# A change to a kernel

A Trainium2 kernel in raw Bass for eight cores. Each change is traced through the code before it is run; then its result is given, and at the end why.

## The inputs

The reference program's inputs, by name, type and shape, before any split over the cores:

~~~text
dense_ctx: float32 [512, 16]
ids: int32 [512, 64]
tbl_0: float32 [12500, 16]
tbl_1: float32 [1000, 16]
tbl_2: float32 [1000, 16]
tbl_3: float32 [125000, 16]
tbl_4: float32 [12500, 16]
tbl_5: float32 [1250, 16]
tbl_6: float32 [12500, 16]
tbl_7: float32 [125000, 16]
tbl_8: float32 [1000, 16]
tbl_9: float32 [1250, 16]
tbl_10: float32 [125000, 16]
tbl_11: float32 [12500, 16]
tbl_12: float32 [1250, 16]
tbl_13: float32 [125000, 16]
tbl_14: float32 [1250, 16]
tbl_15: float32 [1000, 16]
tbl_16: float32 [1250, 16]
tbl_17: float32 [1250, 16]
tbl_18: float32 [12500, 16]
tbl_19: float32 [1000, 16]
tbl_20: float32 [12500, 16]
tbl_21: float32 [12500, 16]
tbl_22: float32 [12500, 16]
tbl_23: float32 [125000, 16]
tbl_24: float32 [1250, 16]
tbl_25: float32 [12500, 16]
tbl_26: float32 [125000, 16]
tbl_27: float32 [1000, 16]
tbl_28: float32 [1250, 16]
tbl_29: float32 [1000, 16]
tbl_30: float32 [125000, 16]
tbl_31: float32 [1250, 16]
tbl_32: float32 [125000, 16]
tbl_33: float32 [12500, 16]
tbl_34: float32 [125000, 16]
tbl_35: float32 [1000, 16]
tbl_36: float32 [1250, 16]
tbl_37: float32 [1000, 16]
tbl_38: float32 [12500, 16]
tbl_39: float32 [12500, 16]
tbl_40: float32 [1250, 16]
tbl_41: float32 [125000, 16]
tbl_42: float32 [125000, 16]
tbl_43: float32 [12500, 16]
tbl_44: float32 [1250, 16]
tbl_45: float32 [1000, 16]
tbl_46: float32 [12500, 16]
tbl_47: float32 [125000, 16]
tbl_48: float32 [12500, 16]
tbl_49: float32 [1000, 16]
tbl_50: float32 [125000, 16]
tbl_51: float32 [12500, 16]
tbl_52: float32 [12500, 16]
tbl_53: float32 [1000, 16]
tbl_54: float32 [12500, 16]
tbl_55: float32 [1250, 16]
tbl_56: float32 [1000, 16]
tbl_57: float32 [1000, 16]
tbl_58: float32 [1000, 16]
tbl_59: float32 [1250, 16]
tbl_60: float32 [12500, 16]
tbl_61: float32 [1250, 16]
tbl_62: float32 [1250, 16]
tbl_63: float32 [1000, 16]
W_top1: float32 [400, 512]
b_top1: float32 [512]
W_top2: float32 [512, 256]
b_top2: float32 [256]
W_top3: float32 [256, 1]
L0_rec_W0: float32 [4096, 128]
L0_rec_W1: float32 [8192, 128]
L0_rec_W2: float32 [8192, 128]
~~~

## The kernel

This version passes the check below. Parts that the changes do not touch are left out, as marked.

~~~python
from contextlib import ExitStack
import numpy as np
import concourse.bass as bass
from concourse import mybir
ALU = mybir.AluOpType
ACT = mybir.ActivationFunctionType
AX = mybir.AxisListType
F32 = mybir.dt.float32
F32R = mybir.dt.float32r
I32 = mybir.dt.int32
CORES = 8
P = 128
B = 512
S = B // CORES
F = 64
D = 16
N = 128
TS = P // D
TILES = S // TS
H1, H2 = 512, 256
BLOCK = 32
GROUPS = [[0], [1], [2, 3], [4, 5], [6, 7]]
NG = len(GROUPS)
GROUP_OF = {t: g for g, tiles in enumerate(GROUPS) for t in tiles}
WIDE = max(len(tiles) for tiles in GROUPS) * P
WIDTH = [len(tiles) * P for tiles in GROUPS]
LOOKUPS = [len(tiles) * TS // 2 for tiles in GROUPS]
LOOKUP0 = [sum(LOOKUPS[:g]) for g in range(NG)]
TURN = 4
NT0 = BLOCK // 2 + 1
WARMUP = 9
TURN_LEAD = 2
TURNED = [1, 2, 3, 4, 8, 12, 16]
ZBUFS = 9
ZHBUFS = 4
SPLIT = [
# ... lines 37 to 42 left out
POOL_PRODUCTS = [[] for _ in GROUPS]
SPLITS = [(g, n) for g in range(NG) for n in SPLIT[g]]
SPLIT_INDEX = {gn: e for e, gn in enumerate(SPLITS)}
Z_INDEX = {}
for g in range(NG):
    for n in range(NT0):
        Z_INDEX[g, n] = sum((n in POOL_PRODUCTS[g]) == (m in POOL_PRODUCTS[h]) for h, m in Z_INDEX)
POOL_Z = [sum(len(POOL_PRODUCTS[h]) for h in range(g)) for g in range(NG + 1)]
DVE_Z = [g * NT0 - POOL_Z[g] for g in range(NG + 1)]
QUAD = 4
QUADS = F // QUAD
SLOTS = TILES * QUADS
YBANKS = 5
TMPS = 4
ROLES = [
    "DDFPPDPVPDPPDVPD",
    "FPDPPVPDPDPVPDPD",
    "FDPDPVPDPDPDPDPD",
    "FDPDPVPDPDPDPDPD",
    "FDPDPVPDPDPDPDPD",
    "FDPDPVPDPDPDPDPD",
    "FDPDPDQDPDQDQDDD",
    "FPDPDQQDQQQDDDDD",
]
ROLE = "".join(ROLES)
FIRST_D = [t * QUADS + ROLES[t].index("D") for t in range(TILES)]
ADD_LAG = 3
CHUNKS = 8
CH = F // CHUNKS
AHEAD = 3
WHOLE_QUADS = 11
EARLY = -1
HIGH_AT = [-1, 0, 1, 3, 4, 6, 8, 9]
LOW_AT = [1, 3, 13, 15, 17, 7, 9, 11]
HIGH_ORDER = sorted(range(CHUNKS), key=lambda c: HIGH_AT[c])
LOW_ORDER = sorted(range(CHUNKS), key=lambda c: LOW_AT[c])
HIGH0_AFTER = 0
BASE1_AT = 0
W0_SUM_AT = 8
def spread(g, head, tail):
    first, last = GROUPS[g - 1][0] * QUADS + head, (GROUPS[g - 1][-1] + 1) * QUADS - tail
    return [first + j * (last - first) // (STEPS - 1) for j in range(STEPS)]
LO_LAG, L0_LAG = 2, 5
STEPS = NT0 + L0_LAG
HEAD = [None, 5, 1, 5, 0]
TAIL = [None, 5, 5, 5, 5]
STEP_SLOT = [None] + [spread(g, HEAD[g], TAIL[g]) for g in range(1, NG)]
POOL_LEAD = 2
POOL_PRODUCTS_AT = {}
for g in range(1, NG):
    for n in POOL_PRODUCTS[g]:
        POOL_PRODUCTS_AT.setdefault(STEP_SLOT[g][n] - POOL_LEAD, []).append((g, n))
W0_HI_SLOT, W0_LO_SLOT = 22, 25
HALVES = 5
HALVES_SLOT = [None] + [GROUPS[g][0] * QUADS - HALVES for g in range(1, NG)]
XT_AT = [None, 4, 1, 5, 0]
XT_SLOT = [None] + [GROUPS[g - 1][0] * QUADS + XT_AT[g] for g in range(1, NG)]
FOLD_FROM = [5] * (TILES - 1) + [3]
H1_SLOT = [10] * (TILES - 1) + [8]
G_SLOT = [15] * (TILES - 1) + [11]
BD_SLOT = [12] * (TILES - 2) + [2, 2]
SH = S // 2
LIN1_BANK = [None, 3, 4, 0]
LIN1_SLOT = {SLOTS - 2: 1, SLOTS - 1: 2}
G_LAST_BANK = [1, 2]
NARROW = SLOTS - 2
L2_FROM = 122
L2_STEP = 11
L2_SECOND = F // 2
COLS = P // SH
LATE_LOOKUPS = [(2, k) for k in range(LOOKUPS[2])]
LOOKUP_FROM = {3: 6, 4: 32}
LOOKUP_STEP = 2
LOOKUP_SLOT = {}
# ... lines 117 to 119 left out
EARLY_LOOKUPS = [(g, k) for g in range(2) for k in range(LOOKUPS[g])]
def acc_ops():
    ops = [(k, 0, k) for k in range(SLOTS) if ROLE[k] == "D"]
    ops += [(v_slot(k), 1, k) for k in range(SLOTS) if ROLE[k] == "V"]
    return [k for _, _, k in sorted(ops)]
def v_slot(k):
    t = k // QUADS
    return min(k + (ADD_LAG if t < TILES - 1 else 1), (t + 1) * QUADS - 1)
ACC_INDEX = {k: e for e, k in enumerate(acc_ops())}
ACT_QUADS = [k for k in range(SLOTS) if ROLE[k] != "D"]
ACT_INDEX = {k: e for e, k in enumerate(ACT_QUADS)}
SECOND = [t * QUADS + ROLES[t].index("P") for t in range(TILES)]
POOL_QUADS = [k for k in range(SLOTS) if ROLE[k] == "P" and k not in SECOND]
CHAIN = {k: 1 if k // QUADS >= TILES - 2 else sum(m // QUADS == k // QUADS and m < k for m in POOL_QUADS) % 2 for k in POOL_QUADS}
CHAIN_INDEX = {k: sum(m < k and CHAIN[m] == CHAIN[k] for m in POOL_QUADS) for k in POOL_QUADS}
SUM_QUADS = [k for k in range(SLOTS) if ROLE[k] == "Q"]
SUM_INDEX = {k: e for e, k in enumerate(SUM_QUADS)}
TMP_QUADS = [k for k in range(SLOTS) if ROLE[k] in "PVQ" and k not in SECOND]
TMP_INDEX = {k: e for e, k in enumerate(TMP_QUADS)}
CHUNKS_AT = {}
# ... lines 140 to 144 left out
TOP_SLOT, TOP_STEP = 98, 4
def accs_by(t):
    return sum(k < t * QUADS for k in ACC_INDEX)
def adds_by(t, chain):
    return sum(k < t * QUADS and CHAIN[k] == chain for k in POOL_QUADS)
def sums_by(t):
    return sum(k < t * QUADS for k in SUM_QUADS)
def acts_by(t):
    return sum(k < t * QUADS for k in ACT_QUADS)
def tower(nc, tables, ids, mask, mask2, eye, eye2, eye4, w0a, w0b, w1, w2, dense, wt1, wt1d, bt1, wt2, bt2, wt3, y):
    with ExitStack() as ctx:
        def sb(name, shape, dt=F32):
            return ctx.enter_context(nc.sbuf_tensor(name, shape, dt))
        def psum(name, shape):
            return ctx.enter_context(nc.psum_tensor(name, shape, F32))
        def sem(name):
            return ctx.enter_context(nc.semaphore(name))
# ... lines 162 to 164 left out
        ident = sb("ident", [P, P])
# ... lines 166 to 170 left out
        xa = sb("xa", [P, 2, WIDE])
        xb = sb("xb", [P, 2, WIDE])
# ... lines 173 to 193 left out
        tmp = sb("tmp", [P, TMPS, QUAD * N])
# ... lines 195 to 205 left out
        yq = psum("yq", [P, YBANKS, QUAD * N])
        l0bank = psum("l0bank", [P, 512])
        gx = psum("gx", [P, 512])
        small = psum("small", [P, 512])
        ids_in = sem("ids_in")
        idx_ready = sem("idx_ready")
        lookups_issued = sem("lookups_issued")
        warmup_ready = sem("warmup_ready")
        ones_ready = sem("ones_ready")
        looked_up = [sem(f"looked_up{g}") for g in range(NG)]
        ident_in = sem("ident_in")
        masks_in = sem("masks_in")
        w0_in = [sem("w0_in0"), sem("w0_in1"), sem("w0_in2")]
        w0_sum = [sem("w0_sum0"), sem("w0_sum1"), sem("w0_sum2")]
        w0_hi_ready = sem("w0_hi_ready")
        w0_lo_ready = sem("w0_lo_ready")
        w1_in = [sem(f"w1_in{c}") for c in range(CHUNKS)]
        w1_hi_ready = sem("w1_hi_ready")
        w1_lo_ready = sem("w1_lo_ready")
        w2_in = sem("w2_in")
        top_in = sem("top_in")
        base_act = sem("base_act")
        base1_act = sem("base1_act")
        base_dve = sem("base_dve")
        base_in = [None, None] + [sem(f"base_in{g}") for g in range(2, NG)]
        turned = sem("turned")
        z_ready = sem("z_ready")
        z_pool = sem("z_pool")
        z_used = sem("z_used")
        z_hi_ready = sem("z_hi_ready")
        z_lo_ready = sem("z_lo_ready")
        h0_whole_ready = sem("h0_whole_ready")
        h0_hi_ready = sem("h0_hi_ready")
        h0_lo_ready = sem("h0_lo_ready")
        h0_summed = sem("h0_summed")
        xt_ready = sem("xt_ready")
        xs_ready = sem("xs_ready")
        xs_hi_ready = sem("xs_hi_ready")
        xs_lo_ready = sem("xs_lo_ready")
# ... lines 245 to 268 left out
        y_out = sem("y_out")
        stage = [w2_sb[:, c * CH:(c + 1) * CH, :] for c in range(CHUNKS)]
        w0b_sb = gbuf[:].rearrange("p i s -> p (i s)")[:, 0:(NT0 - 2) * N].rearrange("p (t n) -> p t n", n=N)
        w0_flat, z_flat = w0[:].rearrange("p t n -> p (t n)"), z[:].rearrange("p b c -> p (b c)")
        wt1_sb = w0_flat[:, 0:3 * H1].rearrange("p (k f) -> p k f", f=H1)
        wt1d_sb = w0_flat[:, 3 * H1:3 * H1 + P]
        wt2_sb, wt3_sb, hid1, hid2, h2part = (
            z_flat[:, a:b].rearrange("p (k f) -> p k f", f=f) for a, b, f in
            ((0, 1024, H2), (1024, 1152, P), (1152, 1408, S), (1408, 1536, P), (1536, 1792, N)))
        wt3_sb, hid2 = wt3_sb[:, 0, :], hid2[:, 0, :]
        bt2_sb = z_flat[0:1, 1792:1792 + H2]
        W0_PARTS = [(1, 6), (6, 11), (11, NT0 - 1)]
        l0acc, xt = l0bank[:, 0:WIDE], l0bank[:, WIDE:]
        g_halves = [gx[:, 0:TS // 2 * F], small[:, 512 - TS // 2 * F:]]
        l2_out = [l0bank[:, 0:N], l0bank[:, N:2 * N]]
        g_last = [yq[:, bank, 0:TS // 2 * F] for bank in G_LAST_BANK]
        lin1_out = [gx[:, 0:S]] + [yq[:, bank, 0:S] for bank in LIN1_BANK[1:]]
        h2_out, lin2_out, y_out_bank = l0bank[:, 2 * N:2 * N + S], small[:, 512 - P:], yq[0:1, G_LAST_BANK[1], 0:S]
        sum_last = yq[:, G_LAST_BANK[0], 512 - TS:]
        dense_rows = [slice(m * BLOCK, m * BLOCK + D) for m in range(H1 // P)]
        large_loads = [(wt1_sb[:, k, :], wt1[:, k, :]) for k in range(3)] + [(wt2_sb[:, k:k + 2, :], wt2[:, k:k + 2, :]) for k in (0, 2)]
        small_loads = [(wt1d_sb[dense_rows[m], :], wt1d[:, m * P:(m + 1) * P]) for m in range(H1 // P)]
        small_loads += [(dense_t[rows, :], dense) for rows in dense_rows]
        small_loads += [(bt1_sb[:], bt1), (bt2_sb, bt2),
                       (wt3_sb[0:S, :], wt3[0:1, :].to_broadcast([S, P])), (wt3_sb[S:P, :], wt3[1:2, :].to_broadcast([S, P])),
                       (ident2[:], eye2), (ident4[:], eye4)]
        TOP_LOADED = 16 * (len(large_loads) + len(small_loads))
        block = ctx.enter_context(nc.Block())
        def raw_cols(g, rows):
            k = LOOKUP0[g]
            return raw[rows, k:k + LOOKUPS[g], :].rearrange("p k d -> p (k d)")
        def base_pieces(g):
            half, buf = WIDTH[g] // 2, g % 2
            pieces = []
            for h in range(2):
                cols, r0 = slice(h * half, (h + 1) * half), h * F
                pieces += [(xa[0:F, buf, cols], raw_cols(g, slice(r0, r0 + F))),
                           (xb[0:F, buf, cols], raw_cols(g, slice(r0, r0 + F))),
                           (xa[F:P, buf, cols], raw_cols(g, slice(r0, r0 + F))),
                           (xb[F:F + BLOCK, buf, cols], raw_cols(g, slice(r0 + BLOCK, r0 + F))),
                           (xb[F + BLOCK:P, buf, cols], raw_cols(g, slice(r0, r0 + BLOCK)))]
            return pieces
        def wait_product(engine, g, n):
            if n in POOL_PRODUCTS[g]:
                engine.wait_ge(z_pool, Z_INDEX[g, n] + 1)
            else:
                engine.wait_ge(z_ready, Z_INDEX[g, n] + 1)
        def make_product(engine, nc_engine, g, n, done):
            a, b = (0, TURN) if n == NT0 - 1 else (n // TURN, n % TURN)
            cols, zi = slice(0, WIDTH[g]), g * NT0 + n
            if n > 0 or g > 0:
                engine.wait_ge(turned, g * len(TURNED) + sum(m <= n for m in TURNED))
            if zi >= ZBUFS:
                engine.wait_ge(z_used, zi - ZBUFS + 1)
            in_a = xa_turned[:, a - 1, cols] if a else xa[:, g % 2, cols]
            in_b = xb_turned[:, b - 1, cols] if b else xb[:, g % 2, cols]
            nc_engine.tensor_tensor(z[:, zi % ZBUFS, cols], in_a, in_b, ALU.mult).then_inc(done, 1)
        def wait_base(engine, g):
            if g == 0:
                engine.wait_ge(base_act, 5)
                engine.wait_ge(base_dve, 5)
            elif g == 1:
                engine.wait_ge(base1_act, 10)
            else:
                engine.wait_ge(base_in[g], 16 * 10)
        def every_other_pair(ap, odd):
            return ap.rearrange("p (a b m) n -> p a b (m n)", b=2, m=2)[:, :, odd, :]
        def quads(sl):
            return sl.rearrange("p (m n) -> p m n", n=N)
        @block.sync
        def _(sp):
            sp.dma_start(ids_sb[:], ids).then_inc(ids_in, 16)
            for part, (a, b) in enumerate(W0_PARTS):
                if part == 2:
                    sp.wait_ge(lookups_issued, 1)
                first, last = (0 if part == 0 else a), (NT0 if b == NT0 - 1 else b)
                sp.dma_start(w0[:, first:last, :], w0a[:, first:last, :]).then_inc(w0_in[part], 16)
                sp.dma_start(w0b_sb[:, a - 1:b - 1, :], w0b[:, a - 1:b - 1, :]).then_inc(w0_in[part], 16)
                if part == 0:
                    sp.dma_start(ident[:], eye).then_inc(ident_in, 16)
            for c in range(CHUNKS):
                if c >= AHEAD:
                    sp.wait_ge(w1_in[c - AHEAD], 16)
                sp.dma_start(stage[c], w1[:, c * CH:(c + 1) * CH, :]).then_inc(w1_in[c], 16)
                if c == 0:
                    sp.dma_start(mask_sb[:], mask).then_inc(masks_in, 16)
                    sp.dma_start(half_mask[:], mask2).then_inc(masks_in, 16)
            def bring_base(g):
                sp.wait_ge(looked_up[g], 16 * LOOKUPS[g])
                sp.wait_ge(z_ready, DVE_Z[g - 1])
                if POOL_Z[g - 1] > 0:
                    sp.wait_ge(z_pool, POOL_Z[g - 1])
                sp.wait_ge(xt_ready, g - 1)
                for out, in_ in base_pieces(g):
                    sp.dma_start(out, in_).then_inc(base_in[g], 16)
            bring_base(2)
            sp.wait_ge(y_ready, WHOLE_QUADS)
            sp.wait_ge(w1_hi_ready, CHUNKS)
            sp.wait_ge(w1_lo_ready, len(LOW_ORDER))
            bring_base(3)
            for e in range(2 * CHUNKS):
                if e == W2_LATE:
                    bring_base(4)
                c = e // 2 * CH
                sp.wait_ge(y_ready, W2_SLOT + e * W2_STEP)
                sp.dma_start(every_other_pair(w2_sb[:, c:c + CH, :], e % 2), every_other_pair(w2[:, c:c + CH, :], e % 2)).then_inc(w2_in, 16)
            sp.wait_ge(z_used, NG * NT0)
            for out, in_ in small_loads:
                sp.dma_start(out, in_).then_inc(top_in, 16)
            for e, (out, in_) in enumerate(large_loads):
                sp.wait_ge(y_ready, TOP_SLOT + e * TOP_STEP)
                sp.dma_start(out, in_).then_inc(top_in, 16)
            sp.wait_ge(y_in_sbuf, 1)
            sp.dma_start(y, y_sb[:]).then_inc(y_out, 16)
            sp.wait_ge(y_out, 16)
        @block.gpsimd
        def _(pool):
            def lookup(g, k):
                col = LOOKUP0[g] + k
                nc.gpsimd.indirect_dma_start(out=raw[:, col, :], out_offset=None, in_=tables,
                                             in_offset=bass.IndirectOffsetOnAxis(ap=idx[:, col:col + 1], axis=0)
                                             ).then_inc(looked_up[g], 16)
            def block_diagonal(t):
                g = GROUP_OF[t]
                pool.wait_ge(xs_ready, g + 1)
                pool.wait_ge(xs_hi_ready, g + 1)
                if t == GROUPS[g][0]:
                    tiles = slice(t, t + len(GROUPS[g]))
                    nc.gpsimd.tensor_tensor(xs_lo[:, tiles, :], xs[:, tiles, :], xs_hi[:, tiles, :].bitcast(F32),
                                            ALU.subtract).then_inc(xs_lo_ready, 1)
                if t >= 2:
                    pool.wait_ge(g_ready, t - 1)
                pool.wait_ge(xs_lo_ready, g + 1)
                for out, in_ in ((bd_hi, xs_hi), (bd_lo, xs_lo)):
                    nc.gpsimd.tensor_tensor(out[:, t % 2], in_[:, t:t + 1, :].bitcast(F32).to_broadcast([P, TS // 2, F]),
                                            half_mask[:].unsqueeze(2).to_broadcast([P, TS // 2, F]), ALU.mult).then_inc(bd_ready, 1)
            def add(k):
                t = k // QUADS
                chain = CHAIN[k]
                pool.wait_ge(act_quad, ACT_INDEX[k] + 1)
                if CHAIN_INDEX[k] > 0:
                    pool.wait_ge(pool_add[chain], 16 * CHAIN_INDEX[k])
                nc.gpsimd.dma_start(acc_p[:, t % 2, chain, :], tmp[:, TMP_INDEX[k] % TMPS, :], accum_op=ALU.add
                                    ).then_inc(pool_add[chain], 16)
            def pool_sum_quad(k):
                acc = acc_p[:, k // QUADS % 2, 0, :]
                pool.wait_ge(act_quad, ACT_INDEX[k] + 1)
                if SUM_INDEX[k] > 0:
                    pool.wait_ge(pool_sum, SUM_INDEX[k])
                nc.gpsimd.tensor_tensor(acc, acc, tmp[:, TMP_INDEX[k] % TMPS, :], ALU.add).then_inc(pool_sum, 1)
            pool.wait_ge(ids_in, 16)
            nc.gpsimd.tensor_tensor(idx[:], ids_sb[:, 0:S // 2], ids_sb[:, S // 2:].to_broadcast([P, S // 2]), ALU.add).then_inc(idx_ready, 1)
            pool.wait_ge(idx_ready, 1)
            for n, (g, k) in enumerate(EARLY_LOOKUPS):
                if n == LOOKUPS[0]:
                    nc.gpsimd.memset(y_sb[:], 0.0).then_inc(lookups_issued, 1)
                lookup(g, k)
            pool.wait_ge(z_used, NT0)
            for g, k in LATE_LOOKUPS:
                lookup(g, k)
            pool.wait_ge(masks_in, 16 * 2)
            for s in range(SLOTS):
                if s % QUADS == BD_SLOT[s // QUADS]:
                    block_diagonal(s // QUADS)
                for g, n in POOL_PRODUCTS_AT.get(s, ()):
                    if n == POOL_PRODUCTS[g][0]:
                        wait_base(pool, g)
                    make_product(pool, nc.gpsimd, g, n, z_pool)
                for g, k in LOOKUP_SLOT.get(s, ()):
                    lookup(g, k)
                if s in CHAIN:
                    add(s)
                if s in SUM_INDEX:
                    pool_sum_quad(s)
            for g in range(NG):
                pool.wait_ge(looked_up[g], 16 * LOOKUPS[g])
        @block.scalar
        def _(act):
            def copy(out, in_, done):
                nc.scalar.activation(out, in_, ACT.Copy).then_inc(done, 1)
            def w1_high(c):
                act.wait_ge(w1_in[c], 16)
                copy(w1_hi[:, c * CH * N:(c + 1) * CH * N], stage[c].rearrange("p i n -> p (i n)"), w1_hi_ready)
            def high(g):
                act.wait_ge(z_used, (g + 1) * NT0)
                if g >= 2:
                    act.wait_ge(y_ready, (GROUPS[g - 2][-1] + 1) * QUADS)
                copy(h0_hi[:, g % 2, 0:WIDTH[g]], l0acc[:, 0:WIDTH[g]], h0_hi_ready)
            def x_out(g):
                act.wait_ge(xt_ready, g + 1)
                n = len(GROUPS[g])
                tiles, x = slice(GROUPS[g][0], GROUPS[g][0] + n), xt[:, 0:n * F].rearrange("p (t i) -> p t i", i=F)
                copy(xs[:, tiles, :], x, xs_ready)
                act.wait_ge(xs_ready, g + 1)
                copy(xs_hi[:, tiles, :], xs[:, tiles, :], xs_hi_ready)
            def z_high(g, n):
                i = SPLIT_INDEX[g, n]
                wait_product(act, g, n)
                if i >= ZHBUFS:
                    act.wait_ge(z_used, SPLITS[i - ZHBUFS][0] * NT0 + SPLITS[i - ZHBUFS][1] + 1)
                copy(z_hi[:, i % ZHBUFS, 0:WIDTH[g]], z[:, (g * NT0 + n) % ZBUFS, 0:WIDTH[g]], z_hi_ready)
            def scale(k):
                t, q = k // QUADS, k % QUADS
                if ROLE[k] == "F" or k == SECOND[t]:
                    act.wait_ge(xs_ready, GROUP_OF[t] + 1)
                    if t >= 2:
                        act.wait_ge(fold, 4 * (t - 2) + 2)
                    out = acc_p[:, t % 2, 0 if ROLE[k] == "F" else 1, :]
                else:
                    m = TMP_INDEX[k]
                    if m >= TMPS:
                        before = TMP_QUADS[m - TMPS]
                        if ROLE[before] == "P":
                            act.wait_ge(pool_add[CHAIN[before]], 16 * (CHAIN_INDEX[before] + 1))
                        elif ROLE[before] == "Q":
                            act.wait_ge(pool_sum, SUM_INDEX[before] + 1)
                        else:
                            act.wait_ge(acc_half, 2 * ACC_INDEX[before] + 2)
                    out = tmp[:, m % TMPS, :]
                act.wait_ge(y_ready, k + 1)
                for m in range(QUAD):
                    i = q * QUAD + m
                    ins = nc.scalar.activation(out[:, m * N:(m + 1) * N], yq[:, k % YBANKS, m * N:(m + 1) * N], ACT.Copy,
                                               scale=xs[:, t, i:i + 1])
                ins.then_inc(act_quad, 1)
            def g_out(t):
                act.wait_ge(g_ready, t + 1)
                for half in range(2):
                    s0 = t * TS + half * TS // 2
                    copy(gbuf[:, :, s0:s0 + TS // 2].rearrange("p i s -> p s i"), g_halves[half].rearrange("p (s i) -> p s i", i=F),
                         g_taken)
            def g_out_last(first, last):
                s0 = (TILES - 1) * TS
                copy(gbuf[:, first:last, s0:s0 + TS // 2].rearrange("p i s -> p s i"),
                     g_last[0].rearrange("p (s i) -> p s i", i=F)[:, :, first:last], g_taken)
            def h1_high(t):
                act.wait_ge(fold, 4 * t + 4)
                if t >= 2:
                    act.wait_ge(g_ready, t - 1)
                copy(h1_hi[:, t % 2, :], h1[:, t % 2, :], h1_hi_ready)
            act.wait_ge(looked_up[0], 16 * LOOKUPS[0])
            for out, in_ in base_pieces(0)[1::2]:
                copy(out, in_, base_act)
            x_out(0)
            for e, c in enumerate(HIGH_ORDER):
                if e == HIGH0_AFTER:
                    act.wait_ge(z_used, NT0)
                    copy(h0_whole[:], l0acc[:, 0:P], h0_whole_ready)
                    high(0)
                if HIGH_AT[c] == EARLY:
                    w1_high(c)
            for s in range(SLOTS):
                t, q = s // QUADS, s % QUADS
                for c in HIGH_ORDER:
                    if HIGH_AT[c] == s:
                        w1_high(c)
                if s == BASE1_AT:
                    act.wait_ge(looked_up[1], 16 * LOOKUPS[1])
                    for out, in_ in base_pieces(1):
                        copy(out, in_, base1_act)
                if s == W0_HI_SLOT:
                    for part in range(len(W0_PARTS)):
                        act.wait_ge(w0_sum[part], 1)
                    copy(w0_hi[:], w0[:], w0_hi_ready)
                for g in range(1, NG):
                    if s == XT_SLOT[g] + 1:
                        x_out(g)
                if ROLE[s] != "D":
                    scale(s)
                if t >= 1 and q == H1_SLOT[t]:
                    h1_high(t - 1)
                if t >= 2 and q == 0:
                    g_out(t - 2)
                for g in range(1, NG):
                    for j in range(STEPS):
                        if s == STEP_SLOT[g][j] and j in SPLIT[g]:
                            z_high(g, j)
                    if s == HALVES_SLOT[g]:
                        high(g)
                if s == (TILES - 1) * QUADS + G_SLOT[TILES - 1] + 1:
                    g_out(TILES - 2)
                    copy(h1sum[:, 0:S - TS], small[:, 0:S - TS], h1sum_part)
            act.wait_ge(l2_ready, 1)
            copy(h2part[:, 0, :], l2_out[0], h2part_ready)
            h1_high(TILES - 1)
            act.wait_ge(g_ready, TILES)
            g_out_last(0, L2_SECOND)
            g_out_last(L2_SECOND, F)
            copy(h1sum[:, S - TS:], sum_last, h2sum_ready)
            act.wait_ge(l2_ready, 2)
            copy(h2part[:, 1, :], l2_out[1], h2part_ready)
            act.wait_ge(top_in, TOP_LOADED)
            for m in range(0, H1 // P, 2):
                act.wait_ge(lin1, m + 1)
                nc.scalar.activation(hid1[:, m, :], lin1_out[m], ACT.Relu, bias=bt1_sb[:, m:m + 1]).then_inc(hid1_act, 1)
        @block.vector
        def _(dve):
            def w0_add(part):
                a, b = W0_PARTS[part]
                dve.wait_ge(w0_in[part], 32)
                nc.vector.tensor_tensor(w0[:, a:b, :], w0[:, a:b, :], w0b_sb[:, a - 1:b - 1, :], ALU.add).then_inc(w0_sum[part], 1)
            def w1_low(c):
                cols = slice(c * CH * N, (c + 1) * CH * N)
                dve.wait_ge(w1_hi_ready, HIGH_ORDER.index(c) + 1)
                nc.vector.tensor_tensor(w1_lo[:, cols], stage[c].rearrange("p i n -> p (i n)"), w1_hi[:, cols].bitcast(F32),
                                        ALU.subtract).then_inc(w1_lo_ready, 1)
            def turn(g, n):
                cols = slice(0, WIDTH[g])
                if n < TURN:
                    out, in_, by = xb_turned[:, n - 1, cols], xb[:, g % 2, cols], n
                elif n == NT0 - 1:
                    out, in_, by = xb_turned[:, TURN - 1, cols], xb[:, g % 2, cols], n
                else:
                    out, in_, by = xa_turned[:, n // TURN - 1, cols], xa[:, g % 2, cols], -n
                nc.vector.stream_shuffle(out, in_, [(u + by) % BLOCK for u in range(BLOCK)]).then_inc(turned, 1)
            def product(g, n):
                if n == 0:
                    wait_base(dve, g)
                    if g >= 1 and POOL_Z[g] > 0:
                        dve.wait_ge(z_pool, POOL_Z[g])
                    for first in range(1, TURN_LEAD):
                        turn(g, first)
                if n not in POOL_PRODUCTS[g]:
                    make_product(dve, nc.vector, g, n, z_ready)
                if n + TURN_LEAD in TURNED:
                    turn(g, n + TURN_LEAD)
            def z_low(g, n):
                i, cols = SPLIT_INDEX[g, n], slice(0, WIDTH[g])
                dve.wait_ge(z_hi_ready, i + 1)
                nc.vector.tensor_tensor(z_lo[:, i % ZHBUFS, cols], z[:, (g * NT0 + n) % ZBUFS, cols],
                                        z_hi[:, i % ZHBUFS, cols].bitcast(F32), ALU.subtract).then_inc(z_lo_ready, 1)
            def low(g):
                cols = slice(0, WIDTH[g])
                dve.wait_ge(h0_hi_ready, g + 1)
                nc.vector.tensor_tensor(h0_lo[:, g % 2, cols], l0acc[:, cols], h0_hi[:, g % 2, cols].bitcast(F32),
                                        ALU.subtract).then_inc(h0_lo_ready, 1)
                first = GROUPS[g][0] * TS
                nc.vector.tensor_reduce(h0sum[:, first:first + WIDTH[g] // D], l0acc[:, cols].rearrange("p (s d) -> p s d", d=D),
                                        AX.X, ALU.add).then_inc(h0_summed, 1)
            def h1_low(t):
                dve.wait_ge(h1_hi_ready, t + 1)
                nc.vector.tensor_tensor(h1_lo[:, t % 2, :], h1[:, t % 2, :], h1_hi[:, t % 2, :].bitcast(F32),
                                        ALU.subtract).then_inc(h1_lo_ready, 1)
            def accumulate(k):
# ... lines 613 to 615 left out
                if k >= NARROW:
                    for m in range(QUAD):
# ... lines 618 to 624 left out
                        if m % 2 == 1:
                            ins.then_inc(acc_half, 1)
                    return
                if k == NARROW - 1:
                    dve.wait_ge(fold, 4 * t + 1)
                if k == FIRST_D[t]:
                    dve.wait_ge(xs_ready, GROUP_OF[t] + 1)
                    if t >= 2:
                        dve.wait_ge(fold, 4 * (t - 1))
# ... lines 634 to 637 left out
                for m in range(QUAD):
# ... lines 639 to 643 left out
                    if m % 2 == 1:
                        ins.then_inc(acc_half, 1)
            def add(k):
                e, acc = ACC_INDEX[k], acc_d[:, (k // QUADS) % 2, :]
                dve.wait_ge(act_quad, ACT_INDEX[k] + 1)
                dve.wait_ge(acc_half, 2 * e)
                nc.vector.tensor_tensor(acc, acc, tmp[:, TMP_INDEX[k] % TMPS, :], ALU.add).then_inc(acc_half, 2)
            def fold_step(t, step):
                acc = acc_d[:, t % 2, :]
                if step < 2:
# ... lines 654 to 659 left out
                    if step == 0 and sums_by(t + 1) > 0:
                        dve.wait_ge(pool_sum, sums_by(t + 1))
                    nc.vector.tensor_tensor(acc, acc, acc_p[:, t % 2, step, :], ALU.add).then_inc(fold, 1)
                elif step == 2:
                    dve.wait_ge(fold, 4 * t + 2)
                    nc.vector.tensor_tensor(acc[:, 0:2 * N], acc[:, 0:2 * N], acc[:, 2 * N:4 * N], ALU.add).then_inc(fold, 1)
                else:
                    dve.wait_ge(fold, 4 * t + 3)
                    if t >= 2:
                        dve.wait_ge(g_ready, t - 1)
                    nc.vector.tensor_tensor(h1[:, t % 2, :], acc[:, 0:N], acc[:, N:2 * N], ALU.add).then_inc(fold, 1)
            def fold_last(step):
                t = TILES - 1
                acc = acc_d[:, t % 2, :]
                if step == 0:
                    dve.wait_ge(acc_half, 2 * ACC_INDEX[NARROW - 1])
                    dve.wait_ge(act_quad, ACT_INDEX[SECOND[t]] + 1)
                    dve.wait_ge(pool_add[1], 16 * adds_by(TILES, 1))
                    nc.vector.tensor_tensor(acc, acc, acc_p[:, t % 2, 1, :], ALU.add).then_inc(fold, 1)
                elif step == 1:
                    dve.wait_ge(acc_half, 2 * (ACC_INDEX[NARROW - 1] + 1))
                    dve.wait_ge(pool_sum, len(SUM_QUADS))
                    nc.vector.tensor_tensor(acc, acc, acc_p[:, t % 2, 0, :], ALU.add).then_inc(fold, 1)
                elif step == 2:
                    dve.wait_ge(fold, 4 * t + 2)
                    nc.vector.tensor_tensor(acc[:, 0:2 * N], acc[:, 0:2 * N], acc[:, 2 * N:4 * N], ALU.add).then_inc(fold, 1)
                else:
                    dve.wait_ge(acc_half, 2 * accs_by(TILES))
                    dve.wait_ge(g_ready, t - 1)
                    nc.vector.tensor_tensor(h1[:, t % 2, :], acc[:, 0:N], acc[:, N:2 * N], ALU.add).then_inc(fold, 1)
            nc.vector.memset(acc_d[:, 0, :], 0.0).then_inc(warmup_ready, 1)
            nc.vector.memset(ones[:], 1.0).then_inc(ones_ready, 1)
            w0_add(0)
            w0_add(1)
            dve.wait_ge(looked_up[0], 16 * LOOKUPS[0])
            for out, in_ in base_pieces(0)[0::2]:
                nc.vector.tensor_copy(out, in_).then_inc(base_dve, 1)
            for n in range(NT0):
                if n == W0_SUM_AT:
                    w0_add(2)
                product(0, n)
            for c in LOW_ORDER:
                if LOW_AT[c] == EARLY:
                    w1_low(c)
            low(0)
            for s in range(SLOTS):
                t, q = s // QUADS, s % QUADS
                for c in LOW_ORDER:
                    if LOW_AT[c] == s:
                        w1_low(c)
                if s == W0_LO_SLOT:
                    dve.wait_ge(w0_hi_ready, 1)
                    nc.vector.tensor_tensor(w0_lo[:], w0[:], w0_hi[:].bitcast(F32), ALU.subtract).then_inc(w0_lo_ready, 1)
                if ROLE[s] == "D":
                    accumulate(s)
# ... lines 715 to 738 left out
            for first, last in ((0, L2_SECOND), (L2_SECOND, F)):
                nc.vector.tensor_copy(gbuf[:, first:last, s0:S].rearrange("p i s -> p s i"),
                                      g_last[1].rearrange("p (s i) -> p s i", i=F)[:, :, first:last]).then_inc(g_taken_last, 1)
            dve.wait_ge(h2turned, 1)
            nc.vector.tensor_copy(h2sum[:], h2_out).then_inc(h2sum_ready, 1)
            dve.wait_ge(top_in, TOP_LOADED)
            for m in range(1, H1 // P, 2):
                dve.wait_ge(lin1, m + 1)
                nc.vector.tensor_scalar(hid1[:, m, :], lin1_out[m], bt1_sb[:, m:m + 1], 0.0, ALU.add, ALU.max).then_inc(hid1_dve, 1)
            dve.wait_ge(lin2, 1)
            nc.vector.scalar_tensor_tensor(out=hid2, in0=lin2_out, scalar=0.0, in1=wt3_sb, op0=ALU.max, op1=ALU.mult,
                                           accum_out=y_half[:]).then_inc(y_half_ready, 1)
            dve.wait_ge(lin3, 1)
            nc.vector.tensor_copy(y_sb[:], y_out_bank).then_inc(y_in_sbuf, 1)
        @block.tensor
        def _(pe):
            def turn_x(g):
                if g == 1:
                    pe.wait_ge(base1_act, 10)
                elif g > 1:
                    pe.wait_ge(base_in[g], 16 * 10)
                if g > 0:
                    pe.wait_ge(h0_lo_ready, g)
                    pe.wait_ge(h0_summed, g)
                for j in range(len(GROUPS[g])):
                    ins = nc.tensor.transpose(xt[:, j * F:(j + 1) * F], xa[0:F, g % 2, j * P:(j + 1) * P], ident[0:F, 0:F])
                ins.then_inc(xt_ready, 1)
            def contract(g, n):
                zi, out = g * NT0 + n, l0acc[:, 0:WIDTH[g]]
                if n == 0:
                    pe.wait_ge(xs_ready, g + 1)
                first, last = n == 0, n == NT0 - 1
                if n in SPLIT[g]:
                    i = SPLIT_INDEX[g, n]
                    pe.wait_ge(z_lo_ready, i + 1)
                    if i == 0:
                        pe.wait_ge(w0_lo_ready, 1)
                    hi, lo = z_hi[:, i % ZHBUFS, 0:WIDTH[g]], z_lo[:, i % ZHBUFS, 0:WIDTH[g]]
                    nc.tensor.matmul(out, w0_hi[:, n, :], hi, start=first, stop=False)
                    nc.tensor.matmul(out, w0_lo[:, n, :], hi, start=False, stop=False)
                    nc.tensor.matmul(out, w0_hi[:, n, :], lo, start=False, stop=last).then_inc(z_used, 1)
                else:
                    wait_product(pe, g, n)
                    nc.tensor.matmul(out, w0[:, n, :], z[:, zi % ZBUFS, 0:WIDTH[g]], start=first, stop=last).then_inc(z_used, 1)
            def bank_free(k):
                if ROLE[k] == "D":
                    pe.wait_ge(acc_half, 2 * ACC_INDEX[k] + 2)
                else:
                    pe.wait_ge(act_quad, ACT_INDEX[k] + 1)
            def l2_free():
                pe.wait_ge(h0_summed, NG)
                pe.wait_ge(xs_ready, NG)
                pe.wait_ge(w2_in, 32 * CHUNKS)
                pe.wait_ge(g_taken, TILES)
            def quad(k):
                t, q = k // QUADS, k % QUADS
                g = GROUP_OF[t]
                if k < WHOLE_QUADS:
                    pe.wait_ge(h0_whole_ready, 1)
                    pe.wait_ge(w1_in[q * QUAD // CH], 16)
                if k == WHOLE_QUADS or q == 0 and g > 0 and t == GROUPS[g][0]:
                    pe.wait_ge(h0_lo_ready, g + 1)
                for c in CHUNKS_AT.get(k, ()):
                    pe.wait_ge(w1_lo_ready, LOW_ORDER.index(c) + 1)
                if k >= YBANKS:
                    bank_free(k - YBANKS)
                col = (t - GROUPS[g][0]) * P
                lhs, rhs = slice(col, col + P), slice(q * QUAD * N, (q + 1) * QUAD * N)
                bank = yq[:, k % YBANKS, :]
                if k < WHOLE_QUADS:
                    c, i = q * QUAD // CH, q * QUAD % CH
                    nc.tensor.matmul(bank, h0_whole[:], stage[c][:, i:i + QUAD, :].rearrange("p i n -> p (i n)"),
                                     start=True, stop=True).then_inc(y_ready, 1)
                    return
                nc.tensor.matmul(bank, h0_hi[:, g % 2, lhs], w1_hi[:, rhs], start=True, stop=False)
                nc.tensor.matmul(bank, h0_hi[:, g % 2, lhs], w1_lo[:, rhs], start=False, stop=False)
                nc.tensor.matmul(bank, h0_lo[:, g % 2, lhs], w1_hi[:, rhs], start=False, stop=True).then_inc(y_ready, 1)
            def layer2(half, i):
                rows = slice(i % COLS * SH, (i % COLS + 1) * SH)
                ins = nc.tensor.matmul(l2_out[half][rows, :], gbuf[:, i, half * SH:(half + 1) * SH], w2_sb[:, i, :],
                                       start=(i < COLS), stop=(i >= F - COLS))
                if i == F - 1:
                    ins.then_inc(l2_ready, 1)
            def h2_turn(half):
                pe.wait_ge(h2part_ready, half + 1)
                ins = nc.tensor.matmul(h2_out[:, half * SH:(half + 1) * SH], h2part[:, half, :], ident4[:], start=True, stop=True)
                if half == 1:
                    ins.then_inc(h2turned, 1)
            def lin1_h1(m):
                nc.tensor.matmul(lin1_out[m], wt1_sb[:, 1, m * P:(m + 1) * P], h1sum[:], start=False, stop=False)
            def g_product(t):
                pe.wait_ge(h1_hi_ready, t + 1)
                pe.wait_ge(bd_ready, 2 * (t + 1))
                out = g_halves
                if t == TILES - 1:
                    out = g_last
                elif t >= 1:
                    pe.wait_ge(g_taken, 2 * t)
                terms = ((h1_hi, bd_hi), (h1_hi, bd_lo), (h1_lo, bd_hi))
                for e, (left, right) in enumerate(terms):
                    if left is h1_lo:
                        pe.wait_ge(h1_lo_ready, t + 1)
                    for half in range(2):
                        rows = slice(half * P // 2, (half + 1) * P // 2)
                        nc.tensor.matmul(out[half], left[rows, t % 2, :], right[rows, t % 2].rearrange("p s i -> p (s i)"),
                                         start=(e == 0), stop=(e == len(terms) - 1))
                nc.tensor.matmul(sum_last if t == TILES - 1 else small[:, t * TS:(t + 1) * TS], h1[:, t % 2, :], mask_sb[:], start=True, stop=True).then_inc(g_ready, 1)
            def lin1_h0(m):
                if m == 0:
                    pe.wait_ge(g_taken, 2 * TILES - 2)
                else:
                    bank_free(SLOTS - 1 - (SLOTS - 1 - LIN1_BANK[m]) % YBANKS)
                nc.tensor.matmul(lin1_out[m], wt1_sb[:, 0, m * P:(m + 1) * P], h0sum[:], start=True, stop=False)
            pe.wait_ge(warmup_ready, 1)
            for _ in range(WARMUP):
                nc.tensor.matmul(yq[:, 0, :], acc_d[:, 0, 0:P], acc_d[:, 0, :], start=True, stop=True)
            pe.wait_ge(ident_in, 16)
            pe.wait_ge(base_act, 5)
            pe.wait_ge(base_dve, 5)
            turn_x(0)
            for n in range(NT0):
                for part, (a, b) in enumerate(W0_PARTS):
                    if n == (0 if part == 0 else a):
                        pe.wait_ge(w0_sum[part], 1)
                contract(0, n)
            for s in range(SLOTS):
                t, q = s // QUADS, s % QUADS
                quad(s)
                if t >= 1 and q == G_SLOT[t]:
                    g_product(t - 1)
                for g in range(1, NG):
                    if s == XT_SLOT[g]:
                        turn_x(g)
                    for j in range(L0_LAG, STEPS):
                        if s == STEP_SLOT[g][j]:
                            contract(g, j - L0_LAG)
                for i in L2_FIELDS.get(s, ()):
                    if i == 0:
                        l2_free()
                    layer2(0, i)
                if s in LIN1_SLOT:
                    pe.wait_ge(top_in, TOP_LOADED)
                    lin1_h0(LIN1_SLOT[s])
            if len(L2_LATE) == F:
# ... lines 883 to 913 left out
            for m in all_m:
                nc.tensor.matmul(lin1_out[m], wt1_sb[:, 2, m * P:(m + 1) * P], h2sum[:], start=False, stop=True).then_inc(lin1, 1)
            for n in all_m:
                if n % 2 == 0:
# ... lines 918 to 920 left out
                for half in range(H2 // P):
                    ins = nc.tensor.matmul(lin2_out[half * S:(half + 1) * S, :], hid1[:, n, :], wt2_sb[:, n, half * P:(half + 1) * P],
                                           start=False, stop=(n == H1 // P - 1))
            ins.then_inc(lin2, 1)
            pe.wait_ge(y_half_ready, 1)
            nc.tensor.matmul(y_out_bank, y_half[:], ident2[:], start=True, stop=True).then_inc(lin3, 1)
def kernel(**inputs):
    import concourse.bacc as _bacc
# ... lines 929 to 934 left out
    quadrant, row = part // BLOCK, part % BLOCK
# ... lines 936 to 939 left out
    w0 = a["L0_rec_W0"]
    def by_rows(w, rows):
        return np.ascontiguousarray(w.reshape(-1, rows, w.shape[-1]).transpose(1, 0, 2))
    mask = (np.arange(P)[:, None] // D == np.arange(TS)).astype(np.float32)
# ... lines 944 to 956 left out
    for core in range(CORES):
        rows = slice(core * S, (core + 1) * S)
        ids, lookups, s0 = a["ids"][rows], [], 0
        for tiles in GROUPS:
# ... lines 961 to 966 left out
    args = [nc.dram_tensor(n, x.shape, mybir.dt.from_np(x.dtype), kind="ExternalInput").ap() for n, x in maps[0].items()]
    args.append(nc.dram_tensor("y_dram", (1, S), F32, kind="ExternalOutput").ap())
# ... lines 969 to 972 left out
~~~

## The check

Each version is built for the chip and then run in the instruction-level simulator with its race detector on. The run must end, and the outputs must be finite and agree with the reference within bounds. A version can fail by a data race, a semaphore race, a deadlock, NaN or inf, wrong values, a read of memory that it has not written, or a refusal by the build. The simulator fills memory that was never written with NaN and refuses most reads of bytes that still belong to an earlier tile. The race detector takes semaphore waits and drains, with what follows from them, as order. Queue order serves between TensorE's matmuls and transposes, except in the row-tile case below; on another engine it does not order a compute instruction's write after an earlier compute instruction's read, whatever the distance. It also counts as data races, when nothing orders them, two engines on one PSUM bank and 32-partition quadrant, reads included; two matmuls from different row tiles of one tiling mode into one bank and quadrant; and two Pool instructions in which different Q7 cores both read or both write the same 16 partitions, the cores being counted from each operand's start partition. A wait on an engine's compute instruction covers its earlier compute instructions. Most reads of SBUF or PSUM bytes last written under another tensor's name are refused, padding included.

## Change 1, to the kernel above

~~~diff
--- before.py
+++ after.py
@@ -55,8 +55,8 @@
 YBANKS = 5
 TMPS = 4
 ROLES = [
-    "DDFPPDPVPDPPDVPD",
-    "FPDPPVPDPDPVPDPD",
+    "DDFPPDPVPDPPDPPP",
+    "FPDPPPDPPDPPDPDD",
     "FDPDPVPDPDPDPDPD",
     "FDPDPVPDPDPDPDPD",
     "FDPDPVPDPDPDPDPD",
@@ -73,11 +73,11 @@
 WHOLE_QUADS = 11
 EARLY = -1
 HIGH_AT = [-1, 0, 1, 3, 4, 6, 8, 9]
-LOW_AT = [1, 3, 13, 15, 17, 7, 9, 11]
+LOW_AT = [1, 3, 14, 18, 20, 7, 9, 11]
 HIGH_ORDER = sorted(range(CHUNKS), key=lambda c: HIGH_AT[c])
 LOW_ORDER = sorted(range(CHUNKS), key=lambda c: LOW_AT[c])
 HIGH0_AFTER = 0
-BASE1_AT = 0
+BASE1_AT = 2
 W0_SUM_AT = 8
 def spread(g, head, tail):
     first, last = GROUPS[g - 1][0] * QUADS + head, (GROUPS[g - 1][-1] + 1) * QUADS - tail
@@ -95,7 +95,7 @@
 W0_HI_SLOT, W0_LO_SLOT = 22, 25
 HALVES = 5
 HALVES_SLOT = [None] + [GROUPS[g][0] * QUADS - HALVES for g in range(1, NG)]
-XT_AT = [None, 4, 1, 5, 0]
+XT_AT = [None, 3, 1, 5, 0]
 XT_SLOT = [None] + [GROUPS[g - 1][0] * QUADS + XT_AT[g] for g in range(1, NG)]
 FOLD_FROM = [5] * (TILES - 1) + [3]
 H1_SLOT = [10] * (TILES - 1) + [8]
@@ -224,6 +224,8 @@
         w1_lo_ready = sem("w1_lo_ready")
         w2_in = sem("w2_in")
         top_in = sem("top_in")
+        select_ready = sem("select_ready")
+        selected = sem("selected")
         base_act = sem("base_act")
         base1_act = sem("base1_act")
         base_dve = sem("base_dve")
@@ -278,7 +280,9 @@
         wt3_sb, hid2 = wt3_sb[:, 0, :], hid2[:, 0, :]
         bt2_sb = z_flat[0:1, 1792:1792 + H2]
         W0_PARTS = [(1, 6), (6, 11), (11, NT0 - 1)]
-        l0acc, xt = l0bank[:, 0:WIDE], l0bank[:, WIDE:]
+        l0acc, xt, xt0 = l0bank[:, 0:WIDE], l0bank[:, WIDE:], yq[:, YBANKS - 1, 0:F]
+        xa_out, xb_out = gx[:, 0:P], small[:, 0:P]
+        select_a, select_b = tmp[:, TMPS - 1, 0:P], tmp[:, TMPS - 1, P:2 * P]
         g_halves = [gx[:, 0:TS // 2 * F], small[:, 512 - TS // 2 * F:]]
         l2_out = [l0bank[:, 0:N], l0bank[:, N:2 * N]]
         g_last = [yq[:, bank, 0:TS // 2 * F] for bank in G_LAST_BANK]
@@ -325,10 +329,10 @@
             nc_engine.tensor_tensor(z[:, zi % ZBUFS, cols], in_a, in_b, ALU.mult).then_inc(done, 1)
         def wait_base(engine, g):
             if g == 0:
-                engine.wait_ge(base_act, 5)
-                engine.wait_ge(base_dve, 5)
+                engine.wait_ge(base_act, 1)
+                engine.wait_ge(base_dve, 1)
             elif g == 1:
-                engine.wait_ge(base1_act, 10)
+                engine.wait_ge(base1_act, 2)
             else:
                 engine.wait_ge(base_in[g], 16 * 10)
         def every_other_pair(ap, odd):
@@ -457,7 +461,7 @@
             def x_out(g):
                 act.wait_ge(xt_ready, g + 1)
                 n = len(GROUPS[g])
-                tiles, x = slice(GROUPS[g][0], GROUPS[g][0] + n), xt[:, 0:n * F].rearrange("p (t i) -> p t i", i=F)
+                tiles, x = slice(GROUPS[g][0], GROUPS[g][0] + n), (xt[:, 0:n * F] if g > 0 else xt0).rearrange("p (t i) -> p t i", i=F)
                 copy(xs[:, tiles, :], x, xs_ready)
                 act.wait_ge(xs_ready, g + 1)
                 copy(xs_hi[:, tiles, :], xs[:, tiles, :], xs_hi_ready)
@@ -506,9 +510,16 @@
                 if t >= 2:
                     act.wait_ge(g_ready, t - 1)
                 copy(h1_hi[:, t % 2, :], h1[:, t % 2, :], h1_hi_ready)
-            act.wait_ge(looked_up[0], 16 * LOOKUPS[0])
-            for out, in_ in base_pieces(0)[1::2]:
-                copy(out, in_, base_act)
+            act.wait_ge(ident_in, 16)
+            for r0 in (0, F):
+                rows, mid, end = slice(r0, r0 + F), r0 + BLOCK, r0 + F
+                copy(select_a[rows, 0:F], ident[rows, r0:end], select_ready)
+                copy(select_a[rows, F:P], ident[rows, r0:end], select_ready)
+                copy(select_b[rows, 0:F], ident[rows, r0:end], select_ready)
+                copy(select_b[rows, F:F + BLOCK], ident[rows, mid:end], select_ready)
+                copy(select_b[rows, F + BLOCK:P], ident[rows, r0:mid], select_ready)
+            act.wait_ge(selected, 1)
+            copy(xa[:, 0, 0:P], xa_out, base_act)
             x_out(0)
             for e, c in enumerate(HIGH_ORDER):
                 if e == HIGH0_AFTER:
@@ -523,9 +534,10 @@
                     if HIGH_AT[c] == s:
                         w1_high(c)
                 if s == BASE1_AT:
-                    act.wait_ge(looked_up[1], 16 * LOOKUPS[1])
-                    for out, in_ in base_pieces(1):
-                        copy(out, in_, base1_act)
+                    act.wait_ge(selected, 3)
+                    copy(xa[:, 1, 0:P], xa_out, base1_act)
+                    act.wait_ge(selected, 4)
+                    copy(xb[:, 1, 0:P], xb_out, base1_act)
                 if s == W0_HI_SLOT:
                     for part in range(len(W0_PARTS)):
                         act.wait_ge(w0_sum[part], 1)
@@ -691,9 +703,8 @@
             nc.vector.memset(ones[:], 1.0).then_inc(ones_ready, 1)
             w0_add(0)
             w0_add(1)
-            dve.wait_ge(looked_up[0], 16 * LOOKUPS[0])
-            for out, in_ in base_pieces(0)[0::2]:
-                nc.vector.tensor_copy(out, in_).then_inc(base_dve, 1)
+            dve.wait_ge(selected, 2)
+            nc.vector.tensor_copy(xb[:, 0, 0:P], xb_out).then_inc(base_dve, 1)
             for n in range(NT0):
                 if n == W0_SUM_AT:
                     w0_add(2)
@@ -752,20 +763,30 @@
             nc.vector.tensor_copy(y_sb[:], y_out_bank).then_inc(y_in_sbuf, 1)
         @block.tensor
         def _(pe):
+            def select_rows(g):
+                pe.wait_ge(looked_up[g], 16 * LOOKUPS[g])
+                for out, select in ((xa_out, select_a), (xb_out, select_b)):
+                    for h in range(2):
+                        rows, cols = slice(h * F, (h + 1) * F), slice(h * F, (h + 1) * F)
+                        ins = nc.tensor.matmul(out[:, cols], select[rows, :], raw_cols(g, rows), start=True, stop=True)
+                    ins.then_inc(selected, 1)
             def turn_x(g):
+                if g == 0:
+                    pe.wait_ge(base_act, 1)
+                    nc.tensor.transpose(xt0, xa[0:F, 0, 0:P], ident[0:F, 0:F]).then_inc(xt_ready, 1)
+                    return
                 if g == 1:
-                    pe.wait_ge(base1_act, 10)
+                    pe.wait_ge(base1_act, 2)
                 elif g > 1:
                     pe.wait_ge(base_in[g], 16 * 10)
-                if g > 0:
-                    pe.wait_ge(h0_lo_ready, g)
-                    pe.wait_ge(h0_summed, g)
+                pe.wait_ge(h0_lo_ready, g)
+                pe.wait_ge(h0_summed, g)
                 for j in range(len(GROUPS[g])):
                     ins = nc.tensor.transpose(xt[:, j * F:(j + 1) * F], xa[0:F, g % 2, j * P:(j + 1) * P], ident[0:F, 0:F])
                 ins.then_inc(xt_ready, 1)
             def contract(g, n):
                 zi, out = g * NT0 + n, l0acc[:, 0:WIDTH[g]]
-                if n == 0:
+                if n == 0 and g > 0:
                     pe.wait_ge(xs_ready, g + 1)
                 first, last = n == 0, n == NT0 - 1
                 if n in SPLIT[g]:
@@ -800,6 +821,8 @@
                     pe.wait_ge(h0_lo_ready, g + 1)
                 for c in CHUNKS_AT.get(k, ()):
                     pe.wait_ge(w1_lo_ready, LOW_ORDER.index(c) + 1)
+                if k == YBANKS - 1:
+                    pe.wait_ge(xs_ready, 1)
                 if k >= YBANKS:
                     bank_free(k - YBANKS)
                 col = (t - GROUPS[g][0]) * P
@@ -853,8 +876,8 @@
             for _ in range(WARMUP):
                 nc.tensor.matmul(yq[:, 0, :], acc_d[:, 0, 0:P], acc_d[:, 0, :], start=True, stop=True)
             pe.wait_ge(ident_in, 16)
-            pe.wait_ge(base_act, 5)
-            pe.wait_ge(base_dve, 5)
+            pe.wait_ge(select_ready, 10)
+            select_rows(0)
             turn_x(0)
             for n in range(NT0):
                 for part, (a, b) in enumerate(W0_PARTS):
@@ -867,6 +890,8 @@
                 if t >= 1 and q == G_SLOT[t]:
                     g_product(t - 1)
                 for g in range(1, NG):
+                    if g == 1 and s == BASE1_AT:
+                        select_rows(g)
                     if s == XT_SLOT[g]:
                         turn_x(g)
                     for j in range(L0_LAG, STEPS):
~~~

### Trace

1. The hunks in order.
- ROLES rows 0 and 1: act, pool and dve quad roles; `tmp` slots, `pool_add`, `acc_half` counts.
- `LOW_AT`, `BASE1_AT` 0 to 2, `XT_AT[1]` 4 to 3: slots of w1_low, base 1 and turn_x(1).
- New semaphores `select_ready`, `selected`.
- New views: `xt0` (yq bank 4), `xa_out` (gx, columns 0:128), `xb_out` (small, columns 0:128), `select_a`/`select_b` (tmp slot 3).
- wait_base: counts 5/5 become 1/1, 10 becomes 2.
- x_out: group 0 reads `xt0`.
- ACT prologue: ten copies build the selectors, then one copy of `xa_out`.
- ACT at slot 2: two PSUM copies replace ten SBUF copies.
- DVE prologue: one copy of `xb_out`.
- PE: `select_rows`, new `turn_x(0)`, contract's wait for g > 0 only, quad 4's wait on `xs_ready`, calls in the prologue and at slot 2.

2. Roles. Tile 0 is now "DDFPPDPVPDPPDPPP": F at 2, SECOND at 3, tmp quads 4, 6, 7, 8 and on. The first four take slots 0 to 3, so slot 3 is first used by k = 8. Tile 1 has F at 0, SECOND at 1. In add(k), `pool.wait_ge(act_quad, ACT_INDEX[k] + 1)` covers the earlier act writes of F and SECOND, so each chain has a base. Last adds in tile 0 fall at slots 14 and 15; ACT reuses a tmp slot behind `pool_add`. All indices derive from ROLES. accumulate and part of fold_step are left out; nothing printed is tied to the old strings.

3. w1 order. LOW_ORDER becomes 0, 1, 5, 6, 7, 2, 3, 4 at DVE slots 1, 3, 7, 9, 11, 14, 18, 20. Could PE need a chunk before DVE can reach it? Quad 11 needs chunk 5 (slot 7), quad 12 chunk 6 (slot 9), quad 14 chunk 7 (slot 11), quad 20 chunk 2 (slot 14), quad 22 chunk 3 (slot 18), quad 24 chunk 4 (slot 20). Each lies earlier in DVE's loop, and CHUNKS_AT itself is left out. No cycle appears.

4. Selectors. ACT waits `ident_in` 16 and writes, for r0 = 0 and 64, `select_a[rows, 0:F]`, `[F:P]`, and three parts of `select_b`. Partitions match on both sides, and 64 + 32 + 32 columns fill 128. For r0 = 64, `ident[64:128, 64:128]` is a 64 identity and `ident[rows, 96:128]` is its second half. This repeats base_pieces: xb rows 64:96 take r0+32 onward, rows 96:128 take r0 onward. Ten increments by ACT alone meet `pe.wait_ge(select_ready, 10)`. Every selector byte is written under tmp before its read.

5. Shapes in `select_rows(0)`. LOOKUPS[0] = 8 // 2 = 4, so raw_cols is [64, 64]; select[rows, :] is [64, 128]; out is [128, 64] at columns 0:64 for h = 0 and 64:128 for h = 1. All of `xa_out` and `xb_out` is written. `looked_up[g]` covers raw. Operands are SBUF and the outputs PSUM: legal.

6. Order of the four matmuls. The nest is out first, then h:
- xa, h = 0: SBUF rows 0:64, bank gx, partitions 0:128;
- xa, h = 1: SBUF rows 64:128, bank gx, partitions 0:128;
- xb, h = 0: rows 0:64, bank small;
- xb, h = 1: rows 64:128, bank small.
Does queue order serve between the first two? The Trainium skill's TensorE page says the row of the tile position follows where lhsT and rhs start in SBUF. So h = 0 is row tile 0 and h = 1 is row tile 64, both of 64 rows by 128 columns: different row tiles of one tiling mode. Both write all four quadrants of gx; their disjoint columns do not separate them, since the bank and quadrant count. The PSUM page states that different row tiles cannot access one bank at once, that software must synchronise them, and that such writes raise the collision error. Between the two calls stands no wait; the only increment is `ins.then_inc(selected, 1)` after h = 1. The pair is unordered, and the small bank has the same pair.

7. Could g_product show the same pattern? It writes `out[half]` with g_halves being gx for rows 0:64 and small for rows 64:128, so each row tile has its own bank; g_last likewise uses yq banks 1 and 2. layer2 puts its outputs at different partitions, and its operands take all 128 rows, so it has no row tiles. The new code differs in just this: one bank receives both row tiles. The finding stands.

8. Does anything end the program before these matmuls? Pool's lookups need only ids; ACT needs `ident_in`, sent by sp before any blocking wait: `if part == 0` precedes part 2's wait. PE's warmup waits on DVE's first memset. So `select_rows(0)` is reached on every schedule, and DVE's `w0_add` calls wait only on loads.

9. After it: ACT waits `selected` 1, copies gx; DVE waits `selected` 2, copies small. PE's transpose waits `base_act` 1 and writes yq bank 4, a bank warmup did not use. ACT reads `xt0` behind `xt_ready` 1, and quad(4) waits `xs_ready` 1, which closes reuse of bank 4. contract(0, 0) drops that wait, but `xt0` is no longer in l0bank, so no reader there is exposed.

10. `select_rows(1)` at slot 2. Is the earlier read of small done? PE passed `z_ready` 1 in contract(0, 0), from a DVE product issued after the `xb_out` copy; the wait covers it. gx was covered by `base_act`. ACT at s = 2 needs `selected` 3 and 4, and PE issues them after quad(2), which depends on `w1_in` and `h0_whole_ready`, both before that point of ACT. turn_x(1) at slot 3 waits `base1_act` 2, which also covers g_product(0) at slot 31. x_out(1) follows at slot 4. No deadlock.

11. tmp slot 3 reuse: scale(8) waits `y_ready` 9, issued by PE after `select_rows(1)`, so that wait covers the selector reads. ACT reads gx behind `selected` 3 while PE writes small, different banks.

12. Weighing. Values, waits and counts hold; the one fault is step 6: two row tiles writing one bank and quadrant back to back with no order, in the prologue and again at slot 2. It does not depend on scheduling and comes first. The forecast is a data race, reported as a PSUM conflict between the h = 0 and h = 1 matmuls of `select_rows(0)` in gx.

Verdict before the run: it fails with a data race (chance of passing: 6 in 100).

### Result

The version failed with a data race.

~~~text
PsumBankConflict: PSUM bank conflict (core 0): PE WRITE(gx) and the earlier PE WRITE(gx) both use PSUM bank 6, partitions 0-31, and nothing orders them: the earlier instruction is PE instruction #10 and engine PE is only synchronized with PE instructions through #0. PSUM collision: two Tensor Engine matmuls from different row tiles (stationary operands at SBUF partitions 0 and 64, tiling mode 64x128) write the same PSUM bank quadrant (partitions 0-127 and 0-127) without ordering. The PE array runs different row tiles of one tiling mode concurrently; on trn2 this is NRT error 1004 (PSUM_COLLISION) at 4 or more fp32 columns per matmul and silently wrong sums at 1-2 columns.
Prior Instruction I-2025 :  PE Matmult wait:S[looked_up0]>=64 out=[dt.float32@gx_set:[[512, 128], [1, 64]]] in=[dt.float32@raw_set:[[512, 64], [1, 64]], dt.float32@tmp_set+1536:[[2048, 64], [1, 128]]] start_tensor_calc=True stop_tensor_calc=True tile_size=(64, 128) tile_position=(0, 0) 
Current Instruction I-2026 :  PE Matmult out=[dt.float32@gx_set+64:[[512, 128], [1, 64]]] in=[dt.float32@raw_set+32768:[[512, 64], [1, 64]], dt.float32@tmp_set+132608:[[2048, 64], [1, 128]]] start_tensor_calc=True stop_tensor_calc=True tile_size=(64, 128) tile_position=(64, 0)  update:S[selected]++1
~~~

## Trying a fix

Step 6 of the trace found this fault. PE instruction #10, out at gx, has tile_position (0, 0); the current one, out at gx+64, has (64, 0). Both belong to `select_rows(0)`. A repair must order h = 1 behind h = 0, in `small` and for `select_rows(1)` too.

~~~diff
--- before.py
+++ after.py
@@ -227,4 +227,5 @@
         select_ready = sem("select_ready")
         selected = sem("selected")
+        half_selected = sem("half_selected")
         base_act = sem("base_act")
         base1_act = sem("base1_act")
@@ -766,9 +767,11 @@
             def select_rows(g):
                 pe.wait_ge(looked_up[g], 16 * LOOKUPS[g])
-                for out, select in ((xa_out, select_a), (xb_out, select_b)):
+                for e, (out, select) in enumerate(((xa_out, select_a), (xb_out, select_b))):
                     for h in range(2):
                         rows, cols = slice(h * F, (h + 1) * F), slice(h * F, (h + 1) * F)
-                        ins = nc.tensor.matmul(out[:, cols], select[rows, :], raw_cols(g, rows), start=True, stop=True)
-                    ins.then_inc(selected, 1)
+                        if h == 1:
+                            pe.wait_ge(half_selected, 2 * g + e + 1)
+                        nc.tensor.matmul(out[:, cols], select[rows, :], raw_cols(g, rows), start=True, stop=True
+                                         ).then_inc(half_selected if h == 0 else selected, 1)
             def turn_x(g):
                 if g == 0:
~~~

Each h = 0 matmul now raises `half_selected`, and PE waits for that count before h = 1: 1 and 2 for group 0, 3 and 4 for group 1. `selected` keeps its counts 1 to 4. The wait depends only on a matmul already issued, so no cycle arises. The new semaphore takes one more of the core's supply. A fault in the changed roles, partly hidden behind left-out lines, could still show; that is the main risk. Chance of passing: 83 in 100.

The patched version passed the check.

The pass confirms that the self-wait on `half_selected` orders each h = 1 matmul behind its h = 0, with the counts on `selected` unchanged; the patched version was not run on a chip. The patch cures the fault and gives up only the overlap of the two row tiles. No run tested group 1 alone. Ordering h = 1 behind h = 0 is not the only repair, though the text before the run says that a repair must do so. Dividing h over two banks, as `g_halves` does, would also keep the row tiles apart, but ACT's and DVE's copies would then share banks and need an order of their own.

## Why change 1 failed

Different row tiles of one tiling mode may not write one PSUM bank and quadrant at the same time, and disjoint columns do not help. The rule stands in the check's text and the Trainium skill's PSUM page, which measured error 1004 for such writes at four or more fp32 columns; each matmul here has 64. Before the change, ACT and DVE copied these base rows with no matmul, and `g_product` kept one bank per row tile.

The trace in hindsight. The verdict, a data race, was right, and step 6 decided it: it named the two `h` matmuls into gx in `select_rows(0)`, their row tiles, the shared quadrants and the missing wait. The forecast in step 12 names `select_rows(0)`, and the wait printed in the message, on `looked_up0`, is that of `select_rows(0)`, the prologue call that step 12 itself places first. Step 7 holds: `g_product` gives each row tile its own bank, and `layer2` takes all rows of `gbuf` and `w2_sb`. Step 2 is incomplete on the reuse of `tmp`: quad 13 takes the slot of the V quad 7 and waits on `acc_half`, not on `pool_add`. Step 3 rested partly on `CHUNKS_AT`, left out, and step 2 on accumulate and fold_step. The result settles the doubt whether queue order serves here. The patched version, which leaves ROLES, `LOW_AT`, the `tmp` reuse and the readers' counts on `selected` alone, showed no fault in what steps 2, 3 and 8 to 11 cover.

To carry over. When a change splits a matmul by contraction rows, check whether operands starting at different SBUF partitions, in one tiling mode, write one PSUM bank and quadrant, and whether a completion wait or an explicit drain, not queue order or disjoint columns, separates them.
